# A change to a kernel

A Trainium2 kernel in raw Bass. Each change is traced through the code before it is run; then its result is given, and at the end why.

## The inputs

From the reference program:

~~~python
kernel_name = 'mk_dlrm_tower_d1_rec_r8_8edde9'
~~~

The reference program's inputs, by name, type and shape:

~~~text
r_bottom_mlp_out: float32 [2048, 128]
ids: int32 [2048, 27]
tbl_0: float32 [1250, 128]
tbl_1: float32 [125000, 128]
tbl_2: float32 [12500, 128]
tbl_3: float32 [1000, 128]
tbl_4: float32 [1000, 128]
tbl_5: float32 [12500, 128]
tbl_6: float32 [1250, 128]
tbl_7: float32 [12500, 128]
tbl_8: float32 [12500, 128]
tbl_9: float32 [1000, 128]
tbl_10: float32 [1250, 128]
tbl_11: float32 [1000, 128]
tbl_12: float32 [1250, 128]
tbl_13: float32 [1250, 128]
tbl_14: float32 [12500, 128]
tbl_15: float32 [12500, 128]
tbl_16: float32 [1250, 128]
tbl_17: float32 [1000, 128]
tbl_18: float32 [1000, 128]
tbl_19: float32 [1000, 128]
tbl_20: float32 [1000, 128]
tbl_21: float32 [12500, 128]
tbl_22: float32 [1000, 128]
tbl_23: float32 [1250, 128]
tbl_24: float32 [1000, 128]
tbl_25: float32 [1250, 128]
tbl_26: float32 [1250, 128]
W_top1: float32 [607, 512]
b_top1: float32 [512]
W_top2: float32 [512, 256]
b_top2: float32 [256]
W_top3: float32 [256, 1]
~~~

## The kernel

This version passes the check below.

~~~python
import concourse.bass as bass
from concourse import mybir
from contextlib import ExitStack
BATCH = 2048
DIM = 128
FEATURES = 27
ROWS = [1250, 125000, 12500, 1000, 1000, 12500, 1250, 12500, 12500, 1000, 1250, 1000, 1250, 1250,
        12500, 12500, 1250, 1000, 1000, 1000, 1000, 12500, 1000, 1250, 1000, 1250, 1250]
HIDDEN1, HIDDEN2 = 512, 256
STEP = 256
STEPS = BATCH // STEP
TILES = STEP // 128
NP = 8
PICK_ROWS, PICK_PART = 1000, 125
PICK_CHUNKS = PICK_ROWS // PICK_PART
PICKED = [f for f in range(FEATURES) if ROWS[f] == PICK_ROWS][:NP]
GATHERED = [f for f in range(FEATURES) if f not in PICKED]
SLOTS = GATHERED + PICKED
NG = len(GATHERED)
HALVES = 2
PASSES = [(0, 0), (1, 0), (0, 1)]
SLOT_PAD = 32
QUADS = 4
PROD_ROWS = (QUADS - 1) * SLOT_PAD + FEATURES
GROUPS = 128 // QUADS
GROUPS_PER_USE = 8
USES = GROUPS // GROUPS_PER_USE
COLS = TILES * GROUPS
SHIFTS = FEATURES // 2
WRAP = FEATURES + SHIFTS
CHUNKS = 3
SHIFTS_PER_CHUNK = 4
CUT = FEATURES // CHUNKS
PAIRS_PER_CHUNK = SHIFTS_PER_CHUNK * FEATURES + CUT
KC1 = 1 + CHUNKS
NC1, NC2 = HIDDEN1 // 128, HIDDEN2 // 128
TURN_WIDTH = 4
TURNS = -(-NG // TURN_WIDTH)
STAGES = 4
PICKS = [("pick", n, None) for n in range(NP)]
TURN = [[("turn", t * TURNS + n) for n in range(TURNS)] for t in range(TILES)]
PROD = [[("prod", t * USES + u) for u in range(USES)] for t in range(TILES)]
ALL = None
def mlp(tile):
    return ([("h1", n, tile) for n in range(NC1)], [("h2", n, tile) for n in range(NC2)], [("y", 0, tile)])
H1, H2, Y = mlp(ALL)
MLP = H1 + H2 + Y
def woven(a, b, lead):
    out, a, b = a[:lead], list(a[lead:]), list(b)
    while a or b:
        out = out + b[:1] + a[:1]
        a, b = a[1:], b[1:]
    return out
(H1_A, H2_A, Y_A), (H1_B, H2_B, Y_B) = mlp(0), mlp(1)
LAST_MLP = H1_A + H2_A + H1_B[:1] + Y_A + H1_B[1:] + H2_B + Y_B
OPENING, INNER, CLOSING, AFTER = "opening", "inner", "closing", "after"
ORDER = {
    OPENING: (woven(PICKS, TURN[0] + TURN[1][:1], 2) + TURN[1][1:2] + PROD[0][:2] + TURN[1][2:3] + PROD[0][2:]
              + TURN[1][3:] + PROD[1]),
    INNER: (woven(PICKS, TURN[0] + TURN[1][:1], 1) + TURN[1][1:2] + PROD[0] + woven(H1[:3], TURN[1][2:], 1) + H1[3:]
            + PROD[1][:1] + H2 + PROD[1][1:2] + Y + PROD[1][2:]),
    CLOSING: (woven(PICKS, TURN[0] + TURN[1][:1], 1) + TURN[1][1:2] + PROD[0] + TURN[1][2:] + H1[:1]
              + PROD[1] + H1[1:] + H2 + Y),
    AFTER: LAST_MLP,
}
SHARED = ("pick", "h1", "h2", "y")
def turn_width(q):
    return min(TURN_WIDTH, NG - TURN_WIDTH * (q % TURNS))
def shared_place(kind, item):
    return [x for x in ORDER[kind] if x[0] in SHARED].index(item)
def pair_rows():
    def row(i, k):
        a, b = SLOTS[i], SLOTS[(i + k) % FEATURES]
        hi, lo = max(a, b), min(a, b)
        return DIM + hi * (hi - 1) // 2 + lo
    rows = []
    for c in range(CHUNKS):
        for k in range(SHIFTS_PER_CHUNK * c + 1, SHIFTS_PER_CHUNK * (c + 1) + 1):
            rows += [row(i, k) for i in range(FEATURES)]
        rows += [row(i, SHIFTS) for i in range(CUT * c, CUT * (c + 1))]
    return rows
def build(nc, gather_ids, pick_ids, bottom_t, tables, w_bottom, w_pairs, b1, w2, b2, w3, out):
    fp32, f32r, i32 = mybir.dt.float32, mybir.dt.float32r, mybir.dt.int32
    ALU, ACT = mybir.AluOpType, mybir.ActivationFunctionType
    ctx = ExitStack()
    with ctx:
        def sb(name, shape, dt):
            return ctx.enter_context(nc.sbuf_tensor(name, shape, dt))
        def pb(name, shape, dt):
            return ctx.enter_context(nc.psum_tensor(name, shape, dt))
        def sem(name):
            return ctx.enter_context(nc.semaphore(name))
        gids_all = sb("gids_all", [128, STEPS, TILES * NG], i32)
        gids = [sb(f"gids{p}", [128, TILES * NG], i32) for p in range(2)]
        rows = sb("rows", [128, 2, TILES, NG * DIM], fp32)
        features = sb("features", [128, TILES, GROUPS, QUADS, SLOT_PAD], fp32)
        pids = sb("pids", [128, NP, STEP], i32)
        onehot = sb("onehot", [128, 2, PICK_CHUNKS, STEP], f32r)
        halves = sb("halves", [128, NP, HALVES, PICK_CHUNKS * DIM], f32r)
        products = sb("products", [128, FEATURES, COLS], fp32)
        x1 = sb("x1", [128, KC1, STEP], fp32)
        x1_half = [sb(f"x1_half{h}", [128, KC1, STEP], f32r) for h in range(HALVES)]
        w1_half = [sb(f"w1_half{h}", [128, KC1, HIDDEN1], f32r) for h in range(HALVES)]
        w2_sb = sb("w2_sb", [128, NC1, HIDDEN2], fp32)
        w3_sb = sb("w3_sb", [128, NC2], fp32)
        b1_sb = sb("b1_sb", [128, NC1], fp32)
        b2_sb = sb("b2_sb", [128, NC2], fp32)
        hid1 = sb("hid1", [128, NC1, STEP], fp32)
        hid2 = sb("hid2", [128, NC2, STEP], fp32)
        y_sb = sb("y_sb", [1, STEP], fp32)
        ident = sb("ident", [128, 128], fp32)
        row_id_i = sb("row_id_i", [128, PICK_CHUNKS], i32)
        row_id = sb("row_id", [128, PICK_CHUNKS], fp32)
        table_size = PICK_CHUNKS * DIM
        staged = [rows[0:PICK_PART, 1, n // 2, n % 2 * table_size:(n % 2 + 1) * table_size] for n in range(STAGES)]
        w1_staged = [hid1[:, n * HIDDEN1 // STEP:(n + 1) * HIDDEN1 // STEP, :].rearrange("p a b -> p (a b)")
                     for n in range(2)]
        turned = [pb(f"turned{n}", [128, TURN_WIDTH, 128], fp32) for n in range(2)]
        prods = [pb(f"prods{n}", [128, GROUPS_PER_USE, 128], fp32) for n in range(2)]
        shared = [pb(f"shared{n}", [128, 512], fp32) for n in range(2)]
        scratch = nc.dram_tensor("scratch", (128, WRAP, COLS), fp32, kind="Internal").ap()
        gids_loaded = sem("gids_loaded")
        gids_copied = sem("gids_copied")
        carried = sem("carried")
        pids_loaded = sem("pids_loaded")
        bottom_loaded = sem("bottom_loaded")
        table_loaded = [sem(f"table_loaded{n}") for n in range(STAGES)]
        weights_loaded = sem("weights_loaded")
        w1_loaded = [sem(f"w1_loaded{n}") for n in range(2)]
        w1_added = sem("w1_added")
        w1_split = sem("w1_split")
        w1_high = sem("w1_high")
        x1_high = sem("x1_high")
        x1_split = sem("x1_split")
        ident_zero = sem("ident_zero")
        ident_ready = sem("ident_ready")
        iota_ready = sem("iota_ready")
        consts_ready = sem("consts_ready")
        padded = sem("padded")
        high_ready = sem("high_ready")
        low_ready = sem("low_ready")
        gathered = [[sem(f"gathered{p}{q}") for q in range(TILES * TURNS)] for p in range(2)]
        onehot_ready = sem("onehot_ready")
        shared_full = sem("shared_full")
        shared_free = sem("shared_free")
        turned_full = sem("turned_full")
        turned_free = sem("turned_free")
        prods_full = sem("prods_full")
        prods_free = sem("prods_free")
        scratch_written = sem("scratch_written")
        pairs_loaded = sem("pairs_loaded")
        last_pairs_loaded = sem("last_pairs_loaded")
        y_stored = sem("y_stored")
        def of_tile(cols, tile):
            if tile is ALL:
                return cols
            return cols.rearrange("d (g t m) -> d g t m", g=QUADS, t=TILES)[:, :, tile, :]
        PAIR_LOADS = CHUNKS * (SHIFTS_PER_CHUNK + 1)
        WEIGHT_LOADS = 4
        def first(s):
            return type(s) is int and s == 0
        def shared_before(s):
            return 0 if first(s) else s * (NP + len(MLP)) - len(MLP)
        def shared_bank(s, par, place):
            return shared[place % 2 if first(s) else (par * (NP + len(MLP)) + len(MLP) + place) % 2]
        def run_steps(engine, body):
            body(0, 0, OPENING)
            with engine.Fori(0, (STEPS - 2) // 2) as i:
                body(i * 2 + 1, 1, INNER)
                body(i * 2 + 2, 0, INNER)
            body(STEPS - 1, 1, CLOSING)
        block = ctx.enter_context(nc.Block())
        @block.gpsimd
        def _(pool):
            nc.gpsimd.memset(ident[:, :], 0.0).then_inc(ident_zero, 1)
            nc.gpsimd.iota(row_id_i[:, :], pattern=[[1, PICK_CHUNKS]], base=0,
                           channel_multiplier=PICK_CHUNKS).then_inc(iota_ready, 1)
            pool.wait_ge(ident_zero, 1)
            nc.gpsimd.affine_select(out=ident[:, :], in_=ident[:, :], compare_op=ALU.not_equal, fill=1.0,
                                    base=0, pattern=[[-1, 128]], channel_multiplier=1).then_inc(ident_ready, 1)
            pool.wait_ge(gids_loaded, 16)
            nc.gpsimd.tensor_copy(gids[0][:, :], gids_all[:, 0, :]).then_inc(gids_copied, 1)
            def step(s, par, k, last=False):
                pool.wait_ge(gids_copied, s + 1)
                pool.sem_inc(carried, 1)
                for t in range(TILES):
                    if not k_is_0(k):
                        pool.wait_ge(turned_full, (s - 2) * (TILES * TURNS) + (t + 1) * TURNS)
                        pool.sem_inc(carried, 1)
                    elif par == 1:
                        pool.wait_ge(low_ready, NP)
                    for g, f in enumerate(GATHERED):
                        pool.indirect_dma_start(
                            rows[:, par, t, g * DIM:(g + 1) * DIM], None, tables[f][:, :],
                            bass.IndirectOffsetOnAxis(ap=gids[par][:, t * NG + g:t * NG + g + 1], axis=0),
                        ).then_inc(gathered[par][t * TURNS + g // TURN_WIDTH], 16)
                    if t == 0 and not last:
                        if not (k_is_0(k) and par == 0):
                            for q in range(TILES * TURNS):
                                pool.wait_ge(gathered[1 - par][q], 16 * turn_width(q) * (k + par))
                            pool.sem_inc(carried, 1)
                        nc.gpsimd.tensor_copy(gids[1 - par][:, :], gids_all[:, s + 1, :]).then_inc(gids_copied, 1)
            def k_is_0(k):
                return type(k) is int and k == 0
            step(0, 0, 0)
            step(1, 1, 0)
            with pool.Fori(1, STEPS // 2 - 1) as i:
                step(i * 2, 0, i)
                step(i * 2 + 1, 1, i)
            step(STEPS - 2, 0, STEPS // 2 - 1)
            step(STEPS - 1, 1, STEPS // 2 - 1, last=True)
        @block.sync
        def _(sp):
            def load_pids(s):
                sp.dma_start(pids[:, :, :], pick_ids[s, :, :].partition_broadcast(128)).then_inc(pids_loaded, 16)
            def load_bottom(s):
                sp.dma_start(x1[:, 0, :], bottom_t[s, :, :]).then_inc(bottom_loaded, 16)
            def store_y(s):
                sp.dma_start(out[s, :, :], y_sb[:, :]).then_inc(y_stored, 16)
            def finish_y(s, kind):
                sp.wait_ge(shared_free, shared_before(s) + shared_place(kind, Y[0]) + 1)
                store_y(s - 1)
                sp.wait_ge(y_stored, s * 16)
            sp.dma_start(gids_all[:, :, :], gather_ids[:, :, :]).then_inc(gids_loaded, 16)
            load_pids(0)
            for n, f in enumerate(PICKED):
                if n >= STAGES:
                    sp.wait_ge(low_ready, n - STAGES + 1)
                sp.dma_start(staged[n % STAGES], tables[f].rearrange("(p c) d -> p (c d)", p=PICK_PART)
                             ).then_inc(table_loaded[n % STAGES], 16)
            sp.dma_start(w1_staged[0], w_bottom[0, :, :]).then_inc(w1_loaded[0], 16)
            sp.dma_start(w1_staged[1], w_bottom[1, :, :]).then_inc(w1_loaded[1], 16)
            for c in range(CHUNKS):
                if c == 0:
                    sp.wait_ge(w1_added, 1)
                else:
                    sp.wait_ge(w1_split, c)
                sp.dma_start(w1_staged[(c + 1) % 2][0:PAIRS_PER_CHUNK, :], w_pairs[c, :, :]
                             ).then_inc(w1_loaded[(c + 1) % 2], 16)
            def relayout(s, tiles=range(TILES), loaded=pairs_loaded):
                t0, n_tiles = tiles[0], len(tiles)
                cols = slice(t0 * GROUPS, (t0 + n_tiles) * GROUPS)
                sp.wait_ge(prods_free, s * (TILES * USES) + (t0 + n_tiles) * USES)
                sp.dma_start(scratch[:, 0:FEATURES, cols], products[:, :, cols]).then_inc(scratch_written, 16)
                sp.dma_start(scratch[:, FEATURES:WRAP, cols], products[:, 0:SHIFTS, cols]).then_inc(scratch_written, 16)
                sp.wait_ge(scratch_written, s * 32 + 32 * (t0 + 1))
                by_quad = scratch.rearrange("(g i) j m -> g (i j m)", g=QUADS)
                one_on = (WRAP + 1) * COLS
                def diagonal(c, part, shift, i0, n):
                    start = i0 * one_on + shift * COLS
                    src = by_quad[:, start:start + n * one_on].rearrange("g (i x) -> i g x", i=n)[:, :, cols]
                    dst = x1[part:part + n, 1 + c, :].rearrange("q (g m) -> q g m", g=QUADS)[:, :, cols]
                    sp.dma_start(dst, src).then_inc(loaded, 16)
                for c in range(CHUNKS):
                    for r in range(SHIFTS_PER_CHUNK):
                        diagonal(c, r * FEATURES, SHIFTS_PER_CHUNK * c + r + 1, 0, FEATURES)
                    diagonal(c, SHIFTS_PER_CHUNK * FEATURES, SHIFTS, CUT * c, CUT)
            def step(s, par, kind):
                if kind != CLOSING:
                    sp.wait_ge(onehot_ready, s * NP + NP)
                    load_pids(s + 1)
                if kind == INNER:
                    finish_y(s, kind)
                elif kind == CLOSING:
                    sp.wait_ge(x1_split, s)
                load_bottom(s)
                if kind != CLOSING:
                    relayout(s)
                else:
                    relayout(s, [0])
                    relayout(s, [1], last_pairs_loaded)
                    finish_y(s, kind)
            run_steps(sp, step)
            sp.wait_ge(shared_free, shared_before(STEPS) + len(LAST_MLP))
            store_y(STEPS - 1)
            sp.wait_ge(y_stored, 16 * STEPS)
        @block.scalar
        def _(act):
            def load_weights():
                act.dma_start(w2_sb[:, :, :], w2.rearrange("(c p) n -> p c n", p=128)).then_inc(weights_loaded, 16)
                act.dma_start(w3_sb[:, :], w3[:, :]).then_inc(weights_loaded, 16)
                act.dma_start(b1_sb[:, :], b1[:, :]).then_inc(weights_loaded, 16)
                act.dma_start(b2_sb[:, :], b2[:, :]).then_inc(weights_loaded, 16)
            def high_half(n):
                act.wait_ge(table_loaded[n % STAGES], 16 * (n // STAGES + 1))
                nc.scalar.copy(halves[0:PICK_PART, n, 0, :], staged[n % STAGES]).then_inc(high_ready, 1)
            for n in range(STAGES):
                high_half(n)
                if n == 0:
                    load_weights()
            def copy_shared(s, par, kind, item):
                what, n, tile = item
                place = shared_place(kind, item)
                src = shared_bank(s, par, place)[:, 0:STEP if tile is ALL else 128]
                act.wait_ge(shared_full, shared_before(s) + place + 1)
                if item == H1[0]:
                    act.wait_ge(weights_loaded, 16 * WEIGHT_LOADS)
                    act.wait_ge(w1_split, KC1)
                if what == "pick":
                    ins = nc.scalar.copy(features[:, :, :, :, NG + n].rearrange("d t m g -> d g t m"),
                                         src.rearrange("d (g t m) -> d g t m", g=QUADS, t=TILES))
                elif what == "h1":
                    ins = nc.scalar.activation(of_tile(hid1[:, n, :], tile), src, ACT.Relu, bias=b1_sb[:, n:n + 1])
                elif what == "h2":
                    ins = nc.scalar.activation(of_tile(hid2[:, n, :], tile), src, ACT.Relu, bias=b2_sb[:, n:n + 1])
                else:
                    if kind == AFTER:
                        act.wait_ge(y_stored, 16 * (STEPS - 1))
                    ins = nc.scalar.copy(of_tile(y_sb[0:1, :], tile), src[0:1, :])
                ins.then_inc(shared_free, 1)
            def copy_turned(s, q):
                t, n = divmod(q, TURNS)
                act.wait_ge(turned_full, s * (TILES * TURNS) + q + 1)
                width = turn_width(q)
                dst = features[:, t, :, :, TURN_WIDTH * n:TURN_WIDTH * n + width].rearrange("d m g f -> d g m f")
                nc.scalar.copy(dst, turned[q % 2][:, 0:width, :].rearrange("d f (g m) -> d g m f", g=QUADS)
                               ).then_inc(turned_free, 1)
            def copy_products(s, q):
                t, u = divmod(q, USES)
                if q == 0 and first(s):
                    act.wait_ge(padded, 1)
                elif q == 0:
                    act.wait_ge(scratch_written, s * 32)
                act.wait_ge(prods_full, s * (TILES * USES) + q + 1)
                m0 = t * GROUPS + GROUPS_PER_USE * u
                for g in range(QUADS):
                    quad = slice(SLOT_PAD * g, min(SLOT_PAD * (g + 1), PROD_ROWS))
                    last = nc.scalar.copy(products[quad, :, m0:m0 + GROUPS_PER_USE].rearrange("p j m -> p m j"),
                                          prods[q % 2][quad, :, FEATURES * g:FEATURES * (g + 1)])
                last.then_inc(prods_free, 1)
            def step(s, par, kind):
                for item in ORDER[kind]:
                    if item[0] == "turn":
                        copy_turned(s, item[1])
                    elif item[0] == "prod":
                        copy_products(s, item[1])
                    else:
                        if kind == OPENING and item[1] + STAGES < NP:
                            high_half(item[1] + STAGES)
                        copy_shared(s, par, kind, item)
            run_steps(act, step)
            step(STEPS, 0, AFTER)
        @block.vector
        def _(dve):
            nc.vector.memset(features[:, :, :, :, FEATURES:SLOT_PAD], 0.0)
            nc.vector.memset(products[SLOT_PAD * (QUADS - 1):, :, :], 0.0).then_inc(padded, 1)
            dve.wait_ge(iota_ready, 1)
            nc.vector.tensor_copy(row_id[:, :], row_id_i[:, :]).then_inc(consts_ready, 1)
            dve.wait_ge(consts_ready, 1)
            def low_half(n):
                dve.wait_ge(high_ready, n + 1)
                nc.vector.tensor_tensor(halves[0:PICK_PART, n, 1, :], staged[n % STAGES],
                                        halves[0:PICK_PART, n, 0, :].bitcast(fp32),
                                        ALU.subtract).then_inc(low_ready, 1)
            def split_w1():
                for c in range(KC1):
                    used = slice(0, DIM if c == 0 else PAIRS_PER_CHUNK)
                    here = w1_staged[c % 2][used, :]
                    if c == 0:
                        for n in range(2):
                            dve.wait_ge(w1_loaded[n], 16)
                        nc.vector.tensor_tensor(here, here, w1_staged[1], ALU.add).then_inc(w1_added, 1)
                        dve.wait_ge(w1_added, 1)
                    else:
                        dve.wait_ge(w1_loaded[c % 2], 16 * (c // 2 + 1 + c % 2))
                    nc.vector.tensor_copy(w1_half[0][used, c, :], here).then_inc(w1_high, 1)
                    dve.wait_ge(w1_high, c + 1)
                    nc.vector.tensor_tensor(w1_half[1][used, c, :], here, w1_half[0][used, c, :].bitcast(fp32),
                                            ALU.subtract).then_inc(w1_split, 1)
            def split_x1(s, tile=ALL):
                if tile is not ALL:
                    dve.wait_ge(shared_full, shared_before(s) + shared_place(CLOSING, H1[-1]) + 1)
                dve.wait_ge(bottom_loaded, s * 16 + 16)
                if tile == 1:
                    dve.wait_ge(last_pairs_loaded, 16 * PAIR_LOADS)
                else:
                    dve.wait_ge(pairs_loaded, s * (16 * PAIR_LOADS) + 16 * PAIR_LOADS)
                splits = s + 1 if tile is ALL else s + 1 + tile
                blocks = [(slice(0, DIM), 0)] + [(slice(0, PAIRS_PER_CHUNK), 1 + c) for c in range(CHUNKS)]
                for used, c in blocks:
                    last = nc.vector.tensor_copy(of_tile(x1_half[0][used, c, :], tile), of_tile(x1[used, c, :], tile))
                last.then_inc(x1_high, 1)
                dve.wait_ge(x1_high, splits)
                for used, c in blocks:
                    last = nc.vector.tensor_tensor(of_tile(x1_half[1][used, c, :], tile), of_tile(x1[used, c, :], tile),
                                                   of_tile(x1_half[0][used, c, :], tile).bitcast(fp32), ALU.subtract)
                last.then_inc(x1_split, 1)
            def step(s, par, kind):
                dve.wait_ge(pids_loaded, s * 16 + 16)
                for n in range(NP):
                    if n >= 2:
                        if kind == OPENING:
                            low_half(n)
                        dve.wait_ge(shared_full, shared_before(s) + shared_place(kind, PICKS[n - 2]) + 1)
                    elif n == 0 and kind != OPENING:
                        dve.wait_ge(prods_full, (s - 1) * (TILES * USES) + 1)
                    for c in range(PICK_CHUNKS):
                        last = nc.vector.tensor_scalar(onehot[0:PICK_PART, (par * NP + n) % 2, c, :],
                                                       pids[0:PICK_PART, n, :],
                                                       row_id[0:PICK_PART, c:c + 1], None, ALU.is_equal)
                    last.then_inc(onehot_ready, 1)
                    if kind == OPENING and n == 1:
                        low_half(0)
                        low_half(1)
                if kind == OPENING:
                    split_w1()
                else:
                    split_x1(s - 1)
            run_steps(dve, step)
            for t in range(TILES):
                split_x1(STEPS - 1, t)
        @block.tensor
        def _(pe):
            pe.wait_ge(ident_ready, 1)
            def pick(s, par, n, dst):
                pe.wait_ge(onehot_ready, s * NP + n + 1)
                if first(s):
                    pe.wait_ge(low_ready, n + 1)
                for half in range(HALVES):
                    for c in range(PICK_CHUNKS):
                        last = nc.tensor.matmul(dst, halves[0:PICK_PART, n, half, c * DIM:(c + 1) * DIM],
                                                onehot[0:PICK_PART, (par * NP + n) % 2, c, :],
                                                start=(half == 0 and c == 0),
                                                stop=(half == HALVES - 1 and c == PICK_CHUNKS - 1))
                return last
            def layer1(s, n, tile, dst):
                cols = slice(128 * n, 128 * n + 128)
                if n == 0:
                    pe.wait_ge(w1_split, KC1)
                    pe.wait_ge(x1_split, s + (tile or 0))
                for c in range(KC1):
                    used = slice(0, DIM if c == 0 else PAIRS_PER_CHUNK)
                    for wh, xh in PASSES:
                        last = nc.tensor.matmul(dst, w1_half[wh][used, c, cols], of_tile(x1_half[xh][used, c, :], tile),
                                                start=(c == 0 and (wh, xh) == PASSES[0]),
                                                stop=(c == KC1 - 1 and (wh, xh) == PASSES[-1]))
                return last
            def layer2(n, tile, dst):
                for c in range(NC1):
                    last = nc.tensor.matmul(dst, w2_sb[:, c, 128 * n:128 * n + 128],
                                            of_tile(hid1[:, c, :], tile),
                                            start=(c == 0), stop=(c == NC1 - 1))
                return last
            def layer3(tile, dst):
                for c in range(NC2):
                    last = nc.tensor.matmul(dst, w3_sb[:, c:c + 1], of_tile(hid2[:, c, :], tile),
                                            start=(c == 0), stop=(c == NC2 - 1))
                return last
            def fill_shared(s, par, kind, item):
                what, n, tile = item
                place = shared_place(kind, item)
                dst = shared_bank(s, par, place)[:, 0:STEP if tile is ALL else 128]
                if not (first(s) and place < 2):
                    pe.wait_ge(shared_free, shared_before(s) + place - 1)
                if what == "pick":
                    last = pick(s, par, n, dst)
                elif what == "h1":
                    last = layer1(s, n, tile, dst)
                elif what == "h2":
                    pe.wait_ge(shared_free, shared_before(s) + shared_place(kind, mlp(tile)[0][-1]) + 1)
                    last = layer2(n, tile, dst)
                else:
                    pe.wait_ge(shared_free, shared_before(s) + shared_place(kind, mlp(tile)[1][-1]) + 1)
                    last = layer3(tile, dst[0:1, :])
                last.then_inc(shared_full, 1)
            def transpose_rows(s, par, q):
                t, n = divmod(q, TURNS)
                pe.wait_ge(gathered[par][q], (s - par) * (8 * turn_width(q)) + 16 * turn_width(q))
                if not (first(s) and q < 2):
                    pe.wait_ge(turned_free, s * (TILES * TURNS) + q - 1)
                for j in range(turn_width(q)):
                    g = TURN_WIDTH * n + j
                    last = nc.tensor.transpose(turned[q % 2][:, j, :], rows[:, par, t, g * DIM:(g + 1) * DIM],
                                               ident[:, :])
                last.then_inc(turned_full, 1)
            def pair_products(s, kind, q):
                t, u = divmod(q, USES)
                if u == 0:
                    pe.wait_ge(turned_free, s * (TILES * TURNS) + (t + 1) * TURNS)
                    if t == 0:
                        pe.wait_ge(shared_free, shared_before(s) + shared_place(kind, PICKS[-1]) + 1)
                if not (first(s) and q < 2):
                    pe.wait_ge(prods_free, s * (TILES * USES) + q - 1)
                for j in range(GROUPS_PER_USE):
                    group = features[:, t, GROUPS_PER_USE * u + j, :, :]
                    last = nc.tensor.matmul(prods[q % 2][0:PROD_ROWS, j, 0:QUADS * FEATURES], group.rearrange("d g f -> d (g f)")[:, 0:PROD_ROWS],
                                            group[:, :, 0:FEATURES], start=True, stop=True)
                last.then_inc(prods_full, 1)
            def step(s, par, kind):
                for item in ORDER[kind]:
                    if item[0] == "turn":
                        transpose_rows(s, par, item[1])
                    elif item[0] == "prod":
                        pair_products(s, kind, item[1])
                    else:
                        fill_shared(s, par, kind, item)
            run_steps(pe, step)
            step(STEPS, 0, AFTER)
def kernel(**inputs):
    import numpy as np
    import concourse.bacc as bacc
    from concourse.bass_utils import run_bass_kernel_spmd
    a = {name: np.asarray(x) for name, x in inputs.items()}
    ids, w1 = a["ids"], a["W_top1"]
    def in_product_order(x):
        return x.reshape(STEPS, TILES, QUADS, GROUPS, -1).transpose(0, 2, 1, 3, 4).reshape(STEPS, STEP, -1)
    laid = {
        "gather_ids": ids[:, GATHERED].reshape(STEPS, TILES, 128, NG).transpose(2, 0, 1, 3)
                      .reshape(128, STEPS, TILES * NG),
        "pick_ids": in_product_order(ids[:, PICKED]).transpose(0, 2, 1),
        "bottom_t": in_product_order(a["r_bottom_mlp_out"]).transpose(0, 2, 1),
        "w_bottom": np.stack([w1[:DIM], w1[-DIM:]]),
        "w_pairs": w1[pair_rows()].reshape(CHUNKS, PAIRS_PER_CHUNK, HIDDEN1),
        "b1": a["b_top1"].reshape(NC1, 128).T,
        "w2": a["W_top2"],
        "b2": a["b_top2"].reshape(NC2, 128).T,
        "w3": a["W_top3"].reshape(NC2, 128).T,
    }
    laid.update({f"tbl_{f}": a[f"tbl_{f}"] for f in range(FEATURES)})
    laid = {name: np.ascontiguousarray(x) for name, x in laid.items()}
    nc = bacc.Bacc("TRN2", target_bir_lowering=False, num_devices=1)
    ap = {name: nc.dram_tensor(f"in_{name}", x.shape, mybir.dt.from_np(x.dtype), kind="ExternalInput").ap()
          for name, x in laid.items()}
    out = nc.dram_tensor("out_y", (STEPS, 1, STEP), mybir.dt.float32, kind="ExternalOutput").ap()
    build(nc, ap["gather_ids"], ap["pick_ids"], ap["bottom_t"], [ap[f"tbl_{f}"] for f in range(FEATURES)],
          ap["w_bottom"], ap["w_pairs"], ap["b1"], ap["w2"], ap["b2"], ap["w3"], out)
    r = run_bass_kernel_spmd(nc, [{f"in_{name}": x for name, x in laid.items()}], core_ids=[0])
    y = r.results[0]["out_y"].reshape(STEPS, QUADS, TILES, GROUPS)
    return y.transpose(0, 2, 1, 3).reshape(BATCH, 1)
~~~

## The check

Each version is built for the chip and then run in the instruction-level simulator with its race detector on. The run must end, and the outputs must be finite and agree with the reference within bounds. A version can fail by a data race, a semaphore race, a deadlock, NaN or inf, wrong values, a read of memory that it has not written, or a refusal by the build. The simulator fills memory that was never written with NaN and refuses most reads of bytes that still belong to an earlier tile.

## Change 1, to the kernel above

~~~diff
--- before.py
+++ after.py
@@ -37,13 +37,10 @@
 TURN_WIDTH = 4
 TURNS = -(-NG // TURN_WIDTH)
 STAGES = 4
-PICKS = [("pick", n, None) for n in range(NP)]
+PICKS = [("pick", n) for n in range(NP)]
 TURN = [[("turn", t * TURNS + n) for n in range(TURNS)] for t in range(TILES)]
 PROD = [[("prod", t * USES + u) for u in range(USES)] for t in range(TILES)]
-ALL = None
-def mlp(tile):
-    return ([("h1", n, tile) for n in range(NC1)], [("h2", n, tile) for n in range(NC2)], [("y", 0, tile)])
-H1, H2, Y = mlp(ALL)
+H1, H2, Y = [("h1", n) for n in range(NC1)], [("h2", n) for n in range(NC2)], [("y", 0)]
 MLP = H1 + H2 + Y
 def woven(a, b, lead):
     out, a, b = a[:lead], list(a[lead:]), list(b)
@@ -51,23 +48,27 @@
         out = out + b[:1] + a[:1]
         a, b = a[1:], b[1:]
     return out
-(H1_A, H2_A, Y_A), (H1_B, H2_B, Y_B) = mlp(0), mlp(1)
-LAST_MLP = H1_A + H2_A + H1_B[:1] + Y_A + H1_B[1:] + H2_B + Y_B
 OPENING, INNER, CLOSING, AFTER = "opening", "inner", "closing", "after"
 ORDER = {
     OPENING: (woven(PICKS, TURN[0] + TURN[1][:1], 2) + TURN[1][1:2] + PROD[0][:2] + TURN[1][2:3] + PROD[0][2:]
               + TURN[1][3:] + PROD[1]),
     INNER: (woven(PICKS, TURN[0] + TURN[1][:1], 1) + TURN[1][1:2] + PROD[0] + woven(H1[:3], TURN[1][2:], 1) + H1[3:]
             + PROD[1][:1] + H2 + PROD[1][1:2] + Y + PROD[1][2:]),
-    CLOSING: (woven(PICKS, TURN[0] + TURN[1][:1], 1) + TURN[1][1:2] + PROD[0] + TURN[1][2:] + H1[:1]
-              + PROD[1] + H1[1:] + H2 + Y),
-    AFTER: LAST_MLP,
+    CLOSING: (woven(PICKS, TURN[0] + TURN[1][:1], 1) + TURN[1][1:2] + woven(PROD[0], TURN[1][2:], 1) + PROD[1]
+              + H1 + H2 + Y),
+    AFTER: MLP,
 }
 SHARED = ("pick", "h1", "h2", "y")
 def turn_width(q):
     return min(TURN_WIDTH, NG - TURN_WIDTH * (q % TURNS))
 def shared_place(kind, item):
     return [x for x in ORDER[kind] if x[0] in SHARED].index(item)
+PAIR_READS = []
+for _c in range(CHUNKS):
+    PAIR_READS += [(_c, r * FEATURES, SHIFTS_PER_CHUNK * _c + r + 1, 0, FEATURES) for r in range(SHIFTS_PER_CHUNK)]
+    PAIR_READS += [(_c, SHIFTS_PER_CHUNK * FEATURES, SHIFTS, CUT * _c, CUT)]
+LAST_BY_POOL = 4
+ALL_TILES = list(range(TILES))
 def pair_rows():
     def row(i, k):
         a, b = SLOTS[i], SLOTS[(i + k) % FEATURES]
@@ -151,11 +152,14 @@
         pairs_loaded = sem("pairs_loaded")
         last_pairs_loaded = sem("last_pairs_loaded")
         y_stored = sem("y_stored")
-        def of_tile(cols, tile):
-            if tile is ALL:
-                return cols
-            return cols.rearrange("d (g t m) -> d g t m", g=QUADS, t=TILES)[:, :, tile, :]
-        PAIR_LOADS = CHUNKS * (SHIFTS_PER_CHUNK + 1)
+        def of_tiles(cols, tiles):
+            return cols.rearrange("d (g t m) -> d g t m", g=QUADS, t=TILES)[:, :, tiles[0]:tiles[-1] + 1, :]
+        def tile_block(rows_of, n_rows, tiles):
+            flat = rows_of.rearrange("p j c -> p (j c)")
+            cols = len(tiles) * GROUPS
+            start = tiles[0] * GROUPS * n_rows
+            return flat[:, start:start + n_rows * cols].rearrange("p (j c) -> p j c", j=n_rows)
+        PAIR_LOADS = len(PAIR_READS)
         WEIGHT_LOADS = 4
         def first(s):
             return type(s) is int and s == 0
@@ -163,6 +167,19 @@
             return 0 if first(s) else s * (NP + len(MLP)) - len(MLP)
         def shared_bank(s, par, place):
             return shared[place % 2 if first(s) else (par * (NP + len(MLP)) + len(MLP) + place) % 2]
+        def write_scratch(queue, tiles):
+            src, dst = tile_block(products, FEATURES, tiles), tile_block(scratch, WRAP, tiles)
+            queue.dma_start(dst[:, 0:FEATURES, :], src).then_inc(scratch_written, 16)
+            queue.dma_start(dst[:, FEATURES:WRAP, :], src[:, 0:SHIFTS, :]).then_inc(scratch_written, 16)
+        def read_scratch(queue, tiles, reads, loaded):
+            cols = len(tiles) * GROUPS
+            by_quad = scratch.rearrange("(g i) j c -> g (i j c)", g=QUADS)
+            one_on = WRAP * COLS + cols
+            for c, part, shift, i0, n in reads:
+                start = tiles[0] * GROUPS * WRAP + i0 * one_on + shift * cols
+                src = by_quad[:, start:start + n * one_on].rearrange("g (i x) -> i g x", i=n)[:, :, 0:cols]
+                dst = of_tiles(x1[part:part + n, 1 + c, :], tiles).rearrange("q g t m -> q g (t m)")
+                queue.dma_start(dst, src).then_inc(loaded, 16)
         def run_steps(engine, body):
             body(0, 0, OPENING)
             with engine.Fori(0, (STEPS - 2) // 2) as i:
@@ -209,6 +226,8 @@
                 step(i * 2 + 1, 1, i)
             step(STEPS - 2, 0, STEPS // 2 - 1)
             step(STEPS - 1, 1, STEPS // 2 - 1, last=True)
+            pool.wait_ge(scratch_written, STEPS * 32 + 32)
+            read_scratch(pool, [1], PAIR_READS[-LAST_BY_POOL:], last_pairs_loaded)
         @block.sync
         def _(sp):
             def load_pids(s):
@@ -237,24 +256,11 @@
                     sp.wait_ge(w1_split, c)
                 sp.dma_start(w1_staged[(c + 1) % 2][0:PAIRS_PER_CHUNK, :], w_pairs[c, :, :]
                              ).then_inc(w1_loaded[(c + 1) % 2], 16)
-            def relayout(s, tiles=range(TILES), loaded=pairs_loaded):
-                t0, n_tiles = tiles[0], len(tiles)
-                cols = slice(t0 * GROUPS, (t0 + n_tiles) * GROUPS)
-                sp.wait_ge(prods_free, s * (TILES * USES) + (t0 + n_tiles) * USES)
-                sp.dma_start(scratch[:, 0:FEATURES, cols], products[:, :, cols]).then_inc(scratch_written, 16)
-                sp.dma_start(scratch[:, FEATURES:WRAP, cols], products[:, 0:SHIFTS, cols]).then_inc(scratch_written, 16)
-                sp.wait_ge(scratch_written, s * 32 + 32 * (t0 + 1))
-                by_quad = scratch.rearrange("(g i) j m -> g (i j m)", g=QUADS)
-                one_on = (WRAP + 1) * COLS
-                def diagonal(c, part, shift, i0, n):
-                    start = i0 * one_on + shift * COLS
-                    src = by_quad[:, start:start + n * one_on].rearrange("g (i x) -> i g x", i=n)[:, :, cols]
-                    dst = x1[part:part + n, 1 + c, :].rearrange("q (g m) -> q g m", g=QUADS)[:, :, cols]
-                    sp.dma_start(dst, src).then_inc(loaded, 16)
-                for c in range(CHUNKS):
-                    for r in range(SHIFTS_PER_CHUNK):
-                        diagonal(c, r * FEATURES, SHIFTS_PER_CHUNK * c + r + 1, 0, FEATURES)
-                    diagonal(c, SHIFTS_PER_CHUNK * FEATURES, SHIFTS, CUT * c, CUT)
+            def relayout(s, tiles=ALL_TILES):
+                sp.wait_ge(prods_free, s * (TILES * USES) + (tiles[-1] + 1) * USES)
+                write_scratch(sp, tiles)
+                sp.wait_ge(scratch_written, s * 32 + 32)
+                read_scratch(sp, tiles, PAIR_READS, pairs_loaded)
             def step(s, par, kind):
                 if kind != CLOSING:
                     sp.wait_ge(onehot_ready, s * NP + NP)
@@ -268,10 +274,11 @@
                     relayout(s)
                 else:
                     relayout(s, [0])
-                    relayout(s, [1], last_pairs_loaded)
+                    sp.wait_ge(scratch_written, s * 32 + 64)
+                    read_scratch(sp, [1], PAIR_READS[:-LAST_BY_POOL], last_pairs_loaded)
                     finish_y(s, kind)
             run_steps(sp, step)
-            sp.wait_ge(shared_free, shared_before(STEPS) + len(LAST_MLP))
+            sp.wait_ge(shared_free, shared_before(STEPS) + len(MLP))
             store_y(STEPS - 1)
             sp.wait_ge(y_stored, 16 * STEPS)
         @block.scalar
@@ -289,9 +296,9 @@
                 if n == 0:
                     load_weights()
             def copy_shared(s, par, kind, item):
-                what, n, tile = item
+                what, n = item
                 place = shared_place(kind, item)
-                src = shared_bank(s, par, place)[:, 0:STEP if tile is ALL else 128]
+                src = shared_bank(s, par, place)[:, 0:STEP]
                 act.wait_ge(shared_full, shared_before(s) + place + 1)
                 if item == H1[0]:
                     act.wait_ge(weights_loaded, 16 * WEIGHT_LOADS)
@@ -300,13 +307,13 @@
                     ins = nc.scalar.copy(features[:, :, :, :, NG + n].rearrange("d t m g -> d g t m"),
                                          src.rearrange("d (g t m) -> d g t m", g=QUADS, t=TILES))
                 elif what == "h1":
-                    ins = nc.scalar.activation(of_tile(hid1[:, n, :], tile), src, ACT.Relu, bias=b1_sb[:, n:n + 1])
+                    ins = nc.scalar.activation(hid1[:, n, :], src, ACT.Relu, bias=b1_sb[:, n:n + 1])
                 elif what == "h2":
-                    ins = nc.scalar.activation(of_tile(hid2[:, n, :], tile), src, ACT.Relu, bias=b2_sb[:, n:n + 1])
+                    ins = nc.scalar.activation(hid2[:, n, :], src, ACT.Relu, bias=b2_sb[:, n:n + 1])
                 else:
                     if kind == AFTER:
                         act.wait_ge(y_stored, 16 * (STEPS - 1))
-                    ins = nc.scalar.copy(of_tile(y_sb[0:1, :], tile), src[0:1, :])
+                    ins = nc.scalar.copy(y_sb[0:1, :], src[0:1, :])
                 ins.then_inc(shared_free, 1)
             def copy_turned(s, q):
                 t, n = divmod(q, TURNS)
@@ -315,25 +322,31 @@
                 dst = features[:, t, :, :, TURN_WIDTH * n:TURN_WIDTH * n + width].rearrange("d m g f -> d g m f")
                 nc.scalar.copy(dst, turned[q % 2][:, 0:width, :].rearrange("d f (g m) -> d g m f", g=QUADS)
                                ).then_inc(turned_free, 1)
-            def copy_products(s, q):
+            def copy_products(s, q, kind):
                 t, u = divmod(q, USES)
                 if q == 0 and first(s):
                     act.wait_ge(padded, 1)
                 elif q == 0:
                     act.wait_ge(scratch_written, s * 32)
                 act.wait_ge(prods_full, s * (TILES * USES) + q + 1)
-                m0 = t * GROUPS + GROUPS_PER_USE * u
+                if kind == CLOSING:
+                    dst, m0 = tile_block(products, FEATURES, [t]), GROUPS_PER_USE * u
+                else:
+                    dst, m0 = products, t * GROUPS + GROUPS_PER_USE * u
                 for g in range(QUADS):
                     quad = slice(SLOT_PAD * g, min(SLOT_PAD * (g + 1), PROD_ROWS))
-                    last = nc.scalar.copy(products[quad, :, m0:m0 + GROUPS_PER_USE].rearrange("p j m -> p m j"),
+                    last = nc.scalar.copy(dst[quad, :, m0:m0 + GROUPS_PER_USE].rearrange("p j m -> p m j"),
                                           prods[q % 2][quad, :, FEATURES * g:FEATURES * (g + 1)])
                 last.then_inc(prods_free, 1)
+                if kind == CLOSING and q == TILES * USES - 1:
+                    act.wait_ge(prods_free, STEPS * (TILES * USES))
+                    write_scratch(act, [t])
             def step(s, par, kind):
                 for item in ORDER[kind]:
                     if item[0] == "turn":
                         copy_turned(s, item[1])
                     elif item[0] == "prod":
-                        copy_products(s, item[1])
+                        copy_products(s, item[1], kind)
                     else:
                         if kind == OPENING and item[1] + STAGES < NP:
                             high_half(item[1] + STAGES)
@@ -367,23 +380,23 @@
                     dve.wait_ge(w1_high, c + 1)
                     nc.vector.tensor_tensor(w1_half[1][used, c, :], here, w1_half[0][used, c, :].bitcast(fp32),
                                             ALU.subtract).then_inc(w1_split, 1)
-            def split_x1(s, tile=ALL):
-                if tile is not ALL:
+            def split_x1(s, tiles=ALL_TILES):
+                if type(s) is int and s == STEPS - 1:
                     dve.wait_ge(shared_full, shared_before(s) + shared_place(CLOSING, H1[-1]) + 1)
                 dve.wait_ge(bottom_loaded, s * 16 + 16)
-                if tile == 1:
+                if tiles[0] == 0:
+                    dve.wait_ge(pairs_loaded, s * (16 * PAIR_LOADS) + 16 * PAIR_LOADS)
+                else:
                     dve.wait_ge(last_pairs_loaded, 16 * PAIR_LOADS)
-                else:
-                    dve.wait_ge(pairs_loaded, s * (16 * PAIR_LOADS) + 16 * PAIR_LOADS)
-                splits = s + 1 if tile is ALL else s + 1 + tile
+                splits = s + 1 + tiles[0]
                 blocks = [(slice(0, DIM), 0)] + [(slice(0, PAIRS_PER_CHUNK), 1 + c) for c in range(CHUNKS)]
                 for used, c in blocks:
-                    last = nc.vector.tensor_copy(of_tile(x1_half[0][used, c, :], tile), of_tile(x1[used, c, :], tile))
+                    last = nc.vector.tensor_copy(of_tiles(x1_half[0][used, c, :], tiles), of_tiles(x1[used, c, :], tiles))
                 last.then_inc(x1_high, 1)
                 dve.wait_ge(x1_high, splits)
                 for used, c in blocks:
-                    last = nc.vector.tensor_tensor(of_tile(x1_half[1][used, c, :], tile), of_tile(x1[used, c, :], tile),
-                                                   of_tile(x1_half[0][used, c, :], tile).bitcast(fp32), ALU.subtract)
+                    last = nc.vector.tensor_tensor(of_tiles(x1_half[1][used, c, :], tiles), of_tiles(x1[used, c, :], tiles),
+                                                   of_tiles(x1_half[0][used, c, :], tiles).bitcast(fp32), ALU.subtract)
                 last.then_inc(x1_split, 1)
             def step(s, par, kind):
                 dve.wait_ge(pids_loaded, s * 16 + 16)
@@ -408,7 +421,7 @@
                     split_x1(s - 1)
             run_steps(dve, step)
             for t in range(TILES):
-                split_x1(STEPS - 1, t)
+                split_x1(STEPS - 1, [t])
         @block.tensor
         def _(pe):
             pe.wait_ge(ident_ready, 1)
@@ -423,45 +436,45 @@
                                                 start=(half == 0 and c == 0),
                                                 stop=(half == HALVES - 1 and c == PICK_CHUNKS - 1))
                 return last
-            def layer1(s, n, tile, dst):
+            def layer1(s, n, kind, dst):
                 cols = slice(128 * n, 128 * n + 128)
                 if n == 0:
                     pe.wait_ge(w1_split, KC1)
-                    pe.wait_ge(x1_split, s + (tile or 0))
+                    pe.wait_ge(x1_split, s if kind != AFTER else s - 1 + TILES)
                 for c in range(KC1):
                     used = slice(0, DIM if c == 0 else PAIRS_PER_CHUNK)
                     for wh, xh in PASSES:
-                        last = nc.tensor.matmul(dst, w1_half[wh][used, c, cols], of_tile(x1_half[xh][used, c, :], tile),
+                        last = nc.tensor.matmul(dst, w1_half[wh][used, c, cols], x1_half[xh][used, c, :],
                                                 start=(c == 0 and (wh, xh) == PASSES[0]),
                                                 stop=(c == KC1 - 1 and (wh, xh) == PASSES[-1]))
                 return last
-            def layer2(n, tile, dst):
+            def layer2(n, dst):
                 for c in range(NC1):
                     last = nc.tensor.matmul(dst, w2_sb[:, c, 128 * n:128 * n + 128],
-                                            of_tile(hid1[:, c, :], tile),
+                                            hid1[:, c, :],
                                             start=(c == 0), stop=(c == NC1 - 1))
                 return last
-            def layer3(tile, dst):
+            def layer3(dst):
                 for c in range(NC2):
-                    last = nc.tensor.matmul(dst, w3_sb[:, c:c + 1], of_tile(hid2[:, c, :], tile),
+                    last = nc.tensor.matmul(dst, w3_sb[:, c:c + 1], hid2[:, c, :],
                                             start=(c == 0), stop=(c == NC2 - 1))
                 return last
             def fill_shared(s, par, kind, item):
-                what, n, tile = item
+                what, n = item
                 place = shared_place(kind, item)
-                dst = shared_bank(s, par, place)[:, 0:STEP if tile is ALL else 128]
+                dst = shared_bank(s, par, place)[:, 0:STEP]
                 if not (first(s) and place < 2):
                     pe.wait_ge(shared_free, shared_before(s) + place - 1)
                 if what == "pick":
                     last = pick(s, par, n, dst)
                 elif what == "h1":
-                    last = layer1(s, n, tile, dst)
+                    last = layer1(s, n, kind, dst)
                 elif what == "h2":
-                    pe.wait_ge(shared_free, shared_before(s) + shared_place(kind, mlp(tile)[0][-1]) + 1)
-                    last = layer2(n, tile, dst)
-                else:
-                    pe.wait_ge(shared_free, shared_before(s) + shared_place(kind, mlp(tile)[1][-1]) + 1)
-                    last = layer3(tile, dst[0:1, :])
+                    pe.wait_ge(shared_free, shared_before(s) + shared_place(kind, H1[-1]) + 1)
+                    last = layer2(n, dst)
+                else:
+                    pe.wait_ge(shared_free, shared_before(s) + shared_place(kind, H2[-1]) + 1)
+                    last = layer3(dst[0:1, :])
                 last.then_inc(shared_full, 1)
             def transpose_rows(s, par, q):
                 t, n = divmod(q, TURNS)
~~~

### Trace

1. The hunks, in order.
   - The item tuples lose the tile field, and `mlp`/`LAST_MLP` go. CLOSING becomes PICKS/TURN, `woven(PROD[0], TURN[1][2:], 1)`, `PROD[1]`, then H1, H2, Y. AFTER is `MLP`.
   - `PAIR_READS`, `LAST_BY_POOL = 4` and `ALL_TILES` are new.
   - `of_tiles`, `tile_block`, `write_scratch` and `read_scratch` touch `products`, `scratch`, `x1` and `scratch_written`.
   - Pool ends with a wait for 288 and four reads into `x1`.
   - SP `relayout` uses the helpers. In CLOSING it writes tile 0 only, then waits for more and reads 11 pieces of tile 1.
   - ACT `copy_products` in CLOSING uses the tile block, and after the last product it issues `write_scratch(act, [1])`.
   - DVE `split_x1` takes tile lists. PE's AFTER layer 1 waits for both splits.

2. Order lists. Nine tables have 1000 rows and NP takes 8, so NG = 19 and TURNS = 5. In CLOSING, prod 0 needs `turned_free` >= s*10+5, and all of TURN[0] comes earlier. Prod 4 needs s*10+10, and TURN[1][2:] is woven in before PROD[1]. PE and ACT walk the same list, so the alternating two-bank waits see the items in one order. Does the list block itself? No: every item follows its producers.

3. Shared counts. A step has 8 + 7 = 15 shared items, and AFTER has 7. `shared_before(8)` = 8*15-7 = 113, and the final wait is 120. The increments are 8 (step 0) + 7*15 + 7 = 120. `layer1` in AFTER waits for s-1+2 = 9 splits: steps 0 to 6 give 7 and the closing tiles give 2, which makes 9. Closed.

4. Tile block addressing. `products` has 27*64 words per partition; tile 0 fills words 0..863 and tile 1 fills 864..1727. In `scratch` a row holds 40*64 = 2560 words, and tile blocks start at 0 and 1280. For tile 1, `one_on` = 2560+32 and start = 1280 + i0*2592 + shift*32. Row i, column block i+shift, lands at 1280 + i*2560 + (i+shift)*32, as wanted. The largest read has i = 26 and shift = 13, so column 39, the last of 40. The slice length `n*one_on` from start: for n = 27, i0 = 0, shift = 12, tile 1, the end is 1280+384+69984 = 71648, below 32*2560 = 81920. The bounds hold.

5. Operands. Source APs become `i g x` and destinations `q g (t m)`, three dims each; a single tile gives unit t. The destination's partitions stay in dim 0. The DMAs are plain HBM/SBUF copies from ACT, SP and Pool, and none touches PSUM. Nothing here breaks a rule.

6. The `products` rewrite in CLOSING changes layout, so prod 0 writes bytes that step 6's scratch DMAs read. `act.wait_ge(scratch_written, s * 32)` = 224 for s = 7, and steps 0 to 6 give 7*32 = 224 in all. Can a step-7 increment help meet 224? SP's step-7 writes wait for `prods_free` >= 60, which follows prod 3, so no. Closed.

7. Now `scratch_written` in step 7, starting at 224. SP waits for `prods_free` >= 60, issues two writes of tile 0 (+32), then `sp.wait_ge(scratch_written, s * 32 + 32)` = 256. ACT waits for `prods_free` >= 64, its own increments, and issues two writes of tile 1 (+32) on the same semaphore. Does anything order ACT's writes after SP's wait for 256? ACT's step-7 waits before those writes are `turned_full`, `shared_full`, `prods_full` and `prods_free`, plus the 224 above. PE's waits for prods 4 to 7 are `turned_free` and `prods_free`, which come from ACT. None depends on SP passing 256. Before the change SP issued both tiles, with the wait for 256 in between.

8. The values: if SP is held up (it first waits for `x1_split` >= 7 and loads the bottom), ACT can post 32 while SP's own DMAs have not finished. Then 224 + 32 from ACT's two DMAs, or 16 from each queue, meets 256, and SP reads tile 0 before it has landed. The Trainium skill's DMA page states that two DMAs in flight sharing a semaphore can fill each other's counts, and that issuing engines' DMAs interleave without order. So different increments can meet the wait for 256. The waits for 288, on SP and Pool, are the whole total and are safe.

9. Does moving H1 behind PROD[1] remove another edge? Formerly CLOSING's `H1[:1]`, which needs `x1_split` >= 7, came before PROD[1], and SP wrote both tiles behind `sp.wait_ge(x1_split, s)`. Now ACT writes tile 1 of `scratch` before any H1 copy. Step 6's SP reads of `scratch` finish into `pairs_loaded`, which only DVE waits on, in `split_x1(6)` after step 7's one-hots. ACT's chain (picks, `onehot_ready`, `pids_loaded`, prods) does not pass through it. ACT's write of words 1280..2559 per row therefore overlaps step 6's diagonal reads without a proven order: a DRAM write-after-read hazard as well.

10. The rest, briefly. Pool's `x1` writes follow the full 288, which includes SP's step-7 DMAs, issued behind `x1_split` >= 7, so old `x1` reads are done. `last_pairs_loaded` gets 11 + 4 = 15 DMAs and is waited at 16*15. `split_x1` for step 7 waits for step 6's last H1 fill before rewriting `x1_half`. These close.

11. Weighing: two faults come from the same ACT DMAs. The shared count at 256 is ambiguous on every schedule, since two queues post into it with no order between them and the wait. The scratch overlap of step 9 is also unordered, though in usual timing the reads are long finished. The forecast is a semaphore race on `scratch_written`, with a data race on `scratch` as the close alternative.

Verdict before the run: it fails with a semaphore race (chance of passing: 4 in 100).

### Result

The version failed with a data race.

~~~text
RaceCondition: Single-core race (core 0)
WRITE(scratch) without proper synchronization with prior op READ(scratch) that updates pairs_loaded to 1456, but this WRITE only waited on pairs_loaded >= 1440. Both are SDMA packets (numbered per (queue, engine) ring, over the whole run, in the order their producers registered them): prior is packets on HWDGE queue of SP (qSPDynamicHW) engines 0,1,2,3,4,5,6,7,8 (#139 on engine 0); current is packets on HWDGE queue of Activation (qActDynamicHW) engines 0,1,2,3,4,5,6,7,8,9,10,11,12,13,14,15 (#4 on engine 0): different DMA queues, and nothing but a waited semaphore orders packets across queues.  [cut]
Prior Instruction I-1025 :  SP DMACopy wait:S[scratch_written]>=R[SP_tmp_1022] out=[dt.float32@x1_set+256:[[1024, 27], [64, 4], [1, 64]]] in=[dt.float32@scratch_set+64:[[2624, 27], [81920, 4], [1, 64]]] queue=qSPDynamicHW mode=Copy oob_is_err=True cce_op=AluOpType.bypass single_packet=False ant_dge_precooked=True  update:S[pairs_loaded]+=16
Current Instruction I-1601 : ACT DMACopy wait:S[prods_free]>=64 out=[dt.float32@scratch_set+1280:[[2560, 128], [1, 864]]] in=[dt.float32@products_set+864:[[1728, 128], [1, 864]]] queue=qActDynamicHW mode=Copy oob_is_err=True cce_op=AluOpType.bypass single_packet=False ant_dge_precooked=True  update:S[scratch_written]+=16
~~~

## Trying a fix

Step 9 found this: the write at `scratch_set+1280` is ACT's, holding 1440 = 6 * 240; 1456 is step 6's first SP diagonal. The message is cut. Waiting for `scratch_written` 256 on ACT orders both this and step 8's count, since SP's counted writes follow `x1_split` >= 7.

~~~diff
--- before.py
+++ after.py
@@ -341,4 +341,5 @@
                 if kind == CLOSING and q == TILES * USES - 1:
                     act.wait_ge(prods_free, STEPS * (TILES * USES))
+                    act.wait_ge(scratch_written, STEPS * 32)
                     write_scratch(act, [t])
             def step(s, par, kind):
~~~

SP issues its closing tile 0 writes behind `x1_split` >= 7, and DVE reaches 7 only after `pairs_loaded` >= 1680. ACT's wait for 256 counts those writes, so its own increments follow every increment that SP's 256 counts; 288 stays the full total. SP needs only prods 0 to 3 and split 6, so no cycle appears. The remaining risk is a hidden fault in Pool's reads or the closing tile block. Chance of passing: 88 in 100.

The patched version stopped with an error in the simulator.

~~~text
RuntimeError: Attempt to update semaphore #153 last_pairs_loaded in software dma but it must start at 0 and instead its value is 16
~~~

### A second try, on top of the first

The run shows no race on `scratch`; it stops at a second fault that the first one hid. Pool's `read_scratch` posts into `last_pairs_loaded`, as do SP's 11 reads of tile 1. One SP read had already added 16 when Pool's first software DMA used the semaphore, and the message wants 0 there. The Trainium skill's DMA page asks the same in its rules for kernel authors: dedicate one semaphore, at 0 at first DMA use. Both queues start after 288, so either may come first. The line at fault is the change's Pool call with the shared name. A repair needs a semaphore that only Pool's four DMAs raise, and DVE must wait for both parts: 16 * 11 = 176 from SP and 16 * 4 = 64 from Pool. The other semaphores that Pool's DMAs raise, `gathered`, have no other producer.

~~~diff
--- before.py
+++ after.py
@@ -152,4 +152,5 @@
         pairs_loaded = sem("pairs_loaded")
         last_pairs_loaded = sem("last_pairs_loaded")
+        pool_pairs_loaded = sem("pool_pairs_loaded")
         y_stored = sem("y_stored")
         def of_tiles(cols, tiles):
@@ -228,5 +229,5 @@
             step(STEPS - 1, 1, STEPS // 2 - 1, last=True)
             pool.wait_ge(scratch_written, STEPS * 32 + 32)
-            read_scratch(pool, [1], PAIR_READS[-LAST_BY_POOL:], last_pairs_loaded)
+            read_scratch(pool, [1], PAIR_READS[-LAST_BY_POOL:], pool_pairs_loaded)
         @block.sync
         def _(sp):
@@ -389,5 +390,6 @@
                     dve.wait_ge(pairs_loaded, s * (16 * PAIR_LOADS) + 16 * PAIR_LOADS)
                 else:
-                    dve.wait_ge(last_pairs_loaded, 16 * PAIR_LOADS)
+                    dve.wait_ge(last_pairs_loaded, 16 * (PAIR_LOADS - LAST_BY_POOL))
+                    dve.wait_ge(pool_pairs_loaded, 16 * LAST_BY_POOL)
                 splits = s + 1 + tiles[0]
                 blocks = [(slice(0, DIM), 0)] + [(slice(0, PAIRS_PER_CHUNK), 1 + c) for c in range(CHUNKS)]
~~~

Only Pool's four reads raise `pool_pairs_loaded`, so it is 0 at their first use, and DVE's waits for 176 and 64 are each a full total with no further increment. Together they cover the 15 reads of tile 1, so `split_x1` still reads landed data. One more semaphore is a small demand. What remains is a fault past this stop, in the last split or layer 1. Chance of passing: 90 in 100.

The patched version passed the check.

The passing run bears out the edits as a set; the patched version was not run on a chip. The wait for 256 orders both the `scratch` bytes and the shared count, and no run tested the latter alone. It adds more order than the bytes need: ACT's tile 1 write gives up its overlap with SP's tile 0 writes, though the halves are disjoint. The count does need such an order as long as both queues raise `scratch_written` and SP waits for 256. Pool keeps its four reads, and no other printed place needs mending.

## Why change 1 failed

Across queues only a waited semaphore orders DMAs, by the message and the Trainium skill's DMA page. The kernel before the change had SP write both tiles behind `sp.wait_ge(x1_split, s)`, which follows all of step 6's reads. On a chip the reported read, of shift 1, may return step 7's products in rows 19 to 26 of each quad, and reads of a larger shift reach earlier rows too; the harm depends on timing and was not run.

The second fault has its own rule, given by the second message: a semaphore that a software DMA raises must start at 0. Before the change only SP's DMAs raised `last_pairs_loaded`.

The trace in hindsight. Step 11 went wrong. Step 9 had found the race that was reported, but step 11 set it second because "in usual timing the reads are long finished". The detector judges order, not timing.

Step 11 also called the count at 256 ambiguous "on every schedule" and did not ask which fault is met first. The same ACT DMAs cause both, and a DMA's `scratch` access precedes the `scratch_written` increment that it posts on completion. That fits the result, though the message does not state the order of the checks.

The semaphore fault of steps 7 and 8 stands in the code of the failing version, but no run reported it or tested it alone. In the patched version ACT's increments follow the ones that SP's wait for 256 counts, so they are safe there.

Steps 5 and 10 missed the second fault. Step 10 added 11 + 4 = 15 DMAs on `last_pairs_loaded` and wrote "These close"; the total is right, but it did not ask whether SP and Pool may share that semaphore. Step 5's "Nothing here breaks a rule" falls with it.

Step 2 miscounted the tables: ten, not nine, have 1000 rows in `ROWS`. NP takes 8 of them either way, so NG = 19 and TURNS = 5 stand.

To carry over. When a DMA write moves to another engine's queue, list the waits the old queue held before it, and check that the new one waits for the last readers of those bytes. If one DMA is both an access unordered with an earlier one and an ambiguous increment, rank the access first, since the increment comes only on completion. When DMAs move to Pool, their semaphore must be at 0 at the first Pool DMA that raises it, which one that nothing but Pool's DMAs raises ensures: a right total alone does not make sharing legal.
